# How the split query and key parts are copied into the stacked operands, and the semaphores that count those copies

A Trainium2 kernel in raw Bass, reviewed for correctness before it was run.

## The reference

~~~python
import numpy as np
import jax
import jax.numpy as jnp
def _softmax(x, axis=-1):
    return jax.nn.softmax(x, axis=axis)
def _gelu(x):
    return jax.nn.gelu(x, approximate=True)
def _silu(x):
    return jax.nn.silu(x)
def _sigmoid(x):
    return jax.nn.sigmoid(x)
def _layernorm(x, axis=-1, eps=1e-05):
    m = jnp.mean(x, axis=axis, keepdims=True)
    v = jnp.var(x, axis=axis, keepdims=True)
    return (x - m) / jnp.sqrt(v + eps)
def _scatter_add(tgt, idx, src, axis=0):
    return tgt.at[idx].add(src)
def _segment_sum(src, seg, n):
    return jax.ops.segment_sum(src, seg, n)
kernel_name = 'mk_recurrent_d1_jaxref_r8_216fce'
def setup_inputs(seed: int=0):
    np.random.seed(seed)
    _w = jnp.asarray
    def _L0_attn_setup():
        import jax, jax.numpy as jnp
        import numpy as np
        B, T, C, H = (2, 256, 256, 16)
        HD = C // H
        BASE = 10000.0
        def _rope_tables(seq_len, d):
            p = jnp.arange(d // 2, dtype=jnp.float32)
            theta = jnp.power(BASE, -2.0 ** p / d)
            pos = jnp.arange(1, seq_len + 1, dtype=jnp.float32)[:, None]
            c = pos * theta
            ang = jnp.concatenate([c, c], axis=-1)
            return (jnp.cos(ang), jnp.sin(ang))
        def _rope(x):
            d = x.shape[-1]
            cos, sin = _rope_tables(x.shape[-2], d)
            half = d // 2
            x_rot = jnp.concatenate([-x[..., half:], x[..., :half]], axis=-1)
            return x * cos + x_rot * sin
        key = jax.random.key(seed)
        k1, k2, k3 = jax.random.split(key, 3)
        x = jax.random.normal(k1, (B, T, C), dtype=jnp.float32)
        Wqkv = jax.random.normal(k2, (3 * C, C), dtype=jnp.float32) * 0.02
        bqkv = jnp.zeros((3 * C,), dtype=jnp.float32)
        Wo = jax.random.normal(k3, (C, C), dtype=jnp.float32) * 0.02
        bo = jnp.zeros((C,), dtype=jnp.float32)
        return {'x': x, 'Wqkv': Wqkv, 'bqkv': bqkv, 'Wo': Wo, 'bo': bo}
    _L0_attn_in = _L0_attn_setup()
    def _L0_ffn_setup():
        import math
        import jax, jax.numpy as jnp
        import numpy as np
        DIM = 256
        RANK = 8
        B, T = (4, 512)
        def _orthogonal(key, n):
            a = jax.random.normal(key, (n, n), dtype=jnp.float32)
            q, r = jnp.linalg.qr(a)
            q = q * jnp.sign(jnp.diagonal(r))[None, :]
            return q
        key = jax.random.key(seed)
        kx, kf = jax.random.split(key)
        x = jax.random.normal(kx, (B, T, DIM), dtype=jnp.float32)
        fkeys = jax.random.split(kf, RANK)
        factors = jnp.stack([_orthogonal(fkeys[r], DIM) * (r + 1) ** (-0.5) for r in range(RANK)])
        bias = jnp.zeros((DIM,), dtype=jnp.float32)
        return {'x': x, 'factors': factors, 'bias': bias}
    _L0_ffn_in = _L0_ffn_setup()
    _d = {'L0_attn_x': _L0_attn_in['x'], 'L0_attn_Wqkv': _L0_attn_in['Wqkv'], 'L0_attn_bqkv': _L0_attn_in['bqkv'], 'L0_attn_Wo': _L0_attn_in['Wo'], 'L0_attn_bo': _L0_attn_in['bo'], 'L0_ffn_factors': _L0_ffn_in['factors'], 'L0_ffn_bias': _L0_ffn_in['bias']}
    _x0 = _d['L0_attn_x']
    _d['L0_attn_x'] = jax.random.normal(jax.random.fold_in(jax.random.key(seed), 1), (4, 512, 256), dtype=_x0.dtype)
    del _x0
    return _d
def reference(L0_attn_x, L0_attn_Wqkv, L0_attn_bqkv, L0_attn_Wo, L0_attn_bo, L0_ffn_factors, L0_ffn_bias):
    def _L0_attn_ref(x, Wqkv, bqkv, Wo, bo):
        import jax, jax.numpy as jnp
        import numpy as np
        B, T, C, H = (2, 256, 256, 16)
        HD = C // H
        BASE = 10000.0
        def _rope_tables(seq_len, d):
            p = jnp.arange(d // 2, dtype=jnp.float32)
            theta = jnp.power(BASE, -2.0 ** p / d)
            pos = jnp.arange(1, seq_len + 1, dtype=jnp.float32)[:, None]
            c = pos * theta
            ang = jnp.concatenate([c, c], axis=-1)
            return (jnp.cos(ang), jnp.sin(ang))
        def _rope(x):
            d = x.shape[-1]
            cos, sin = _rope_tables(x.shape[-2], d)
            half = d // 2
            x_rot = jnp.concatenate([-x[..., half:], x[..., :half]], axis=-1)
            return x * cos + x_rot * sin
        b, t, c = x.shape
        qkv = x @ Wqkv.T + bqkv
        q, k, v = jnp.split(qkv, 3, axis=-1)
        def to_heads(z):
            return z.reshape(b, t, H, HD).transpose(0, 2, 1, 3)
        q, k, v = (to_heads(q), to_heads(k), to_heads(v))
        q = _rope(q)
        k = _rope(k)
        scale = 1.0 / jnp.sqrt(jnp.float32(HD))
        att = jnp.einsum('bhqd,bhkd->bhqk', q, k) * scale
        causal = jnp.tril(jnp.ones((t, t), dtype=bool))
        att = jnp.where(causal, att, -jnp.inf)
        att = jax.nn.softmax(att, axis=-1)
        y = jnp.einsum('bhqk,bhkd->bhqd', att, v)
        y = y.transpose(0, 2, 1, 3).reshape(b, t, c)
        y = y @ Wo.T + bo
        return y
    def _L0_ffn_ref(x, factors, bias):
        import math
        import jax, jax.numpy as jnp
        import numpy as np
        DIM = 256
        RANK = 8
        B, T = (4, 512)
        def _orthogonal(key, n):
            a = jax.random.normal(key, (n, n), dtype=jnp.float32)
            q, r = jnp.linalg.qr(a)
            q = q * jnp.sign(jnp.diagonal(r))[None, :]
            return q
        rank = factors.shape[0]
        mixed = jnp.einsum('btd,rde->bte', x, factors)
        mixed = mixed / math.sqrt(rank) + bias
        return mixed
    x = L0_attn_x
    xn = _layernorm(x, axis=-1)
    s = _L0_attn_ref(xn, L0_attn_Wqkv, L0_attn_bqkv, L0_attn_Wo, L0_attn_bo)
    g = _silu(_L0_ffn_ref(xn, L0_ffn_factors, L0_ffn_bias))
    x = x + s * g
    return x
_drawn_inputs = setup_inputs
def setup_inputs(seed=0):
    import zlib
    import numpy as np
    out = dict(_drawn_inputs(seed))
    spreads = {'L0_attn_bqkv': (0.0, 0.754), 'L0_attn_bo': (0.0, 0.397), 'L0_ffn_bias': (0.0, 0.8)}
    factors = {'L0_attn_Wqkv': 8.0, 'L0_attn_Wo': 4.974}
    for name, (base, spread) in spreads.items():
        noise = np.random.default_rng([zlib.crc32(name.encode()), seed]).standard_normal(out[name].shape)
        drawn = base * np.exp(spread * noise) if base else spread * noise
        out[name] = jnp.asarray(drawn.astype(out[name].dtype))
    for name, factor in factors.items():
        out[name] = (out[name] * factor).astype(out[name].dtype)
    return out
~~~

## The kernel before

This version passed the check below.

Parts that the change does not touch are left out, as marked.

~~~python
from contextlib import ExitStack
import numpy as np
import concourse.bass as bass
from concourse import mybir
ALU = mybir.AluOpType
ACT = mybir.ActivationFunctionType
AX_X = mybir.AxisListType.X
F32 = mybir.dt.float32
F32R = mybir.dt.float32r
BF16 = mybir.dt.bfloat16
P = 128
B, T, C = 4, 512, 256
H, HD = 16, 16
HALF = HD // 2
RANK = 8
QT = T // P
KC = C // P
Q_PARTS = (0, 0, 1, 1, 0, 2)
K_PARTS = (0, 1, 0, 1, 2, 0)
DOT_ROWS = len(Q_PARTS) * HD
SHIFT_ROWS = 2
ROWS = DOT_ROWS + SHIFT_ROWS
GROUPS = H // 4
PAIRS = H // 2
UNITS = 2
UH = H // UNITS
UR = P // 2
UP = PAIRS // UNITS
UG = GROUPS // UNITS
PARITIES = 2
STACKED_PARTS = (Q_PARTS, K_PARTS)
STACK_DMAS = 2 * 5
FIRST_LOW_DMAS = 2 * 2
EPS = 1e-5
MASKED = -1e30
LOWEST = -3e38
TWO_ONES = float(np.array([0x3F803F80], np.uint32).view(np.float32)[0])
SPLIT_PRODUCTS = ((0, 0), (0, 1), (1, 0))
BANKS = 7
X_SLOTS = 3
PROB_SLOTS = 3
WARM_UP = 12
VECTOR_MASKS_FROM = 1
MAX_CHUNKS = 11
EXP_CHUNKS = 5
def max_chunk(group, c):
    h = 4 * group
    if c < 4:
        return 3, [h + c]
    if c < 8:
        return 2, [h + c - 4]
    if c < 10:
        return 1, [h + 2 * (c - 8), h + 2 * (c - 8) + 1]
    return 0, [h, h + 1, h + 2, h + 3]
def exp_chunk(pair, c):
    h = 2 * pair
    if c < 2:
        return [(h + c, 0, 0)]
    if c < 4:
        return [(h + c - 2, 1, 0), (h + c - 2, 3, 3 * P)]
    return [(h, 2, 0), (h + 1, 2, 2 * P)]
def prob_place(head, key_tile):
    for c in range(EXP_CHUNKS):
        for h, j, col in exp_chunk(head // 2, c):
            if (h, j) == (head, key_tile):
                return c, col
def masked_by_vector(b, heads):
    return len(heads) == 1 or b >= VECTOR_MASKS_FROM
def timed(steps, start, end):
    return [(start + (end - start) * n / len(steps), step) for n, step in enumerate(steps)]
def attention_steps(b, u):
    s = []
    for pair in range(u * UP, (u + 1) * UP):
        before = (b * PAIRS + pair) // 2 - 1
        gb, g = before // GROUPS, before % GROUPS
        for c in range(EXP_CHUNKS):
            s.append(("scores", b, pair * EXP_CHUNKS + c))
            if before >= 0:
                s += [(kind, gb, g) for kind, at in VALUES_AT if at == (pair % 2, c)]
    return s
PROJECT = ((-3.662, 0.02), (-0.717, 1.079), (1.022, 0.935), (3.384, 0.793))
PROJECT_VG = ((-2.304, 1.225), (0.522, 0.108), (2.705, 0.662), (4.587, 0.309))
BIAS_VG = (-1.158, 0.952, 3.244, 4.658)
GATE = (-0.703, 1.602, 3.428, 5.081)
OUTPUT = (2.433, 4.424, 6.547)
END_TURN_Y = 7.577
ATTENTION = ((-0.004, 1), (1, 1.974), (1.974, 2.886), (2.886, 4), (4, 5), (5, 5.984), (5.984, 6.995),
             (6.995, 8))
MAXIMA = ((-1.425, -0.524), (-0.483, 0.51), (0.599, 1.599), (1.577, 2.484), (2.496, 3.536), (3.623, 4.456),
          (4.498, 5.46), (5.424, 6.61))
VALUES_AT = (("values", (0, 2)), ("take_o", (0, 2)), ("turn_o", (1, 0)))
CHAIN_FIRST = (("stats", 0, -0.365), ("rstd", 0, -0.15), ("normalise", 0, -0.1), ("turn_x", 0, 0),
               ("turn_x", 1, 0.072), ("project_qk", 0, 0.156), ("project_qk", 1, 0.25), ("rotate", 0, 0.315),
               ("high", 0, 0.377), ("project_qk", 2, 0.342), ("rest", 0, 0.434), ("middle", 0, 0.422),
               ("project_qk", 3, 0.559), ("low", 0, 0.6), ("stack", 0, 0.715), ("rotate", 1, 0.65),
               ("high", 1, 0.718), ("rest", 1, 0.792), ("middle", 1, 0.818), ("low", 1, 0.861),
               ("stack", 1, 0.893), ("split_gate", 0, 0.61))
CHAIN_SECOND = (("stats", 0, -2.7182), ("rstd", 0, -2.649), ("normalise", 0, -2.708), ("turn_x", 0, -0.019),
                ("turn_x", 1, 0.028), ("project_qk", 0, 0.181), ("project_qk", 1, 0.191), ("rotate", 0, 0.462),
                ("high", 0, 0.408), ("rest", 0, 0.536), ("middle", 0, 0.579), ("low", 0, 0.583),
                ("stack", 0, 1.197), ("project_qk", 2, 0.658), ("project_qk", 3, 0.666), ("rotate", 1, 0.713),
                ("high", 1, 0.961), ("rest", 1, 0.972), ("middle", 1, 1.158), ("low", 1, 1.327),
                ("stack", 1, 1.207))
CHAIN = (("stats", 0, -0.508), ("rstd", 0, -0.599), ("normalise", 0, -0.459), ("turn_x", 0, -0.019),
         ("turn_x", 1, 0.01), ("project_qk", 0, 0.181), ("project_qk", 1, 0.191), ("rotate", 0, 0.414),
         ("high", 0, 0.46), ("rest", 0, 0.558), ("middle", 0, 0.65), ("low", 0, 0.931), ("stack", 0, 0.918),
         ("project_qk", 2, 0.658), ("project_qk", 3, 0.666), ("rotate", 1, 0.836), ("high", 1, 0.898),
         ("rest", 1, 0.961), ("middle", 1, 1.158), ("low", 1, 1.15), ("stack", 1, 1.36))
def plan():
    steps = []
    for b in range(B):
        start, span = PROJECT[b]
        chain = (CHAIN_FIRST, CHAIN_SECOND, CHAIN)[min(b, 2)]
        steps += [(start + span * share, (kind, b, i)) for kind, i, share in chain]
        steps.append((start - 0.8 * span if b >= X_SLOTS else -9.0, ("load", b, 0)))
        start, span = PROJECT_VG[b]
        steps += timed([("project_vg", b, t) for t in range(QT)], start, start + span)
        steps.append((BIAS_VG[b], ("bias_vg", b, 0)))
        steps += [(GATE[b], (kind, b, 0)) for kind in ("gate_tanh", "gate")]
        for u in range(UNITS):
            unit = UNITS * b + u
            n = UG * MAX_CHUNKS
            start, end = MAXIMA[unit]
# ... lines 124 to 130 left out
    steps.append((END_TURN_Y, ("turn_y", b, 0)))
    steps += [(UNITS * B + n, (kind, b, half)) for n, (kind, half) in enumerate((
        ("begin_o", 0), ("begin_o", 1), ("end_values", 0), ("end_values", 1), ("end_take", 0), ("end_take", 1),
        ("end_turn_o", 0), ("end_turn_o", 1), ("end_turn_y", 0), ("end_turn_y", 1),
        ("project_o", 0), ("project_o", 1)))]
    return [step for _, step in sorted(steps, key=lambda s: s[0])]
RING_KINDS = ("turn_x", "project_qk", "project_vg", "maxima", "shift", "scores", "turn_o", "turn_y", "project_o",
              "end_turn_o", "end_turn_y")
def block_kernel(nc, x, wqk, bqk, wv, wo, factors, bias_rows, cos, sin, out):
    steps = plan()
    seen, nth, ring_order = {}, {}, []
    for step in steps:
# ... lines 143 to 147 left out
        if step[0] == "begin_o":
            ring_order.append(("project_o",) + step[1:])
    ring_place = {step: n for n, step in enumerate(ring_order)}
    def count(kind, b, i=0):
        return nth[(kind, b, i)]
    with ExitStack() as ctx:
        def sb(name, shape, dt=F32):
            return ctx.enter_context(nc.sbuf_tensor(name, shape, dt))
        def bank(name):
            return ctx.enter_context(nc.psum_tensor(name, [P, 512], F32))
        def sem(name):
            return ctx.enter_context(nc.semaphore(name))
# ... lines 160 to 176 left out
        xnT = sb("xnT", [P, 2, KC, T], F32R)
        rotated = [sb(f"rotated{u}", [P, 2, T]) for u in range(UNITS)]
        by_sin = sb("by_sin", [P, 2, T])
        parts = sb("parts", [P, 2, 3, 2, T], BF16)
        qk = [[sb(f"stack_{n}{i}", [P, H, T], BF16) for n in "qk"] for i in range(2)]
        vaug = sb("vaug", [P, 2, QT, H, HD + 1])
        gate = sb("gate", [P, 2, QT, C])
        rowmax = sb("rowmax", [P, QT, H])
        shift = sb("shift", [UH, SHIFT_ROWS, T], BF16)
        probs = sb("probs", [P, PROB_SLOTS, EXP_CHUNKS, T])
        oT = sb("oT", [P, T])
        rden = sb("rden", [P, QT, 4])
        y = sb("y", [P, QT, C])
        yT = sb("yT", [P, 2, KC, T], F32R)
        result = sb("result", [P, 2, 2, C])
        stage = probs[:, :, :, :].rearrange("p a c t -> p (a c t)")
        fac_end = KC * RANK * C
        fac = stage[:, 0:fac_end].rearrange("p (k r e) -> p k r e", k=KC, r=RANK)
        raw_qk = stage[:, fac_end:fac_end + KC * 4 * P].rearrange("p (k n) -> p k n", k=KC)
        raw_v, raw_o = (stage[:, a:a + KC * C].rearrange("p (k n) -> p k n", k=KC)
                        for a in (fac_end + KC * 4 * P, fac_end + KC * (4 * P + C)))
        o_ps = bank("o_ps")
        ring_ps = [bank(f"ring_ps{i}") for i in range(BANKS)]
        s_weights = sem("weights_loaded")
        s_vweights = sem("vg_weights_loaded")
        s_first_x = [sem(f"first_x_loaded{i}") for i in range(2)]
        s_x = [sem(f"x_loaded{i}") for i in range(X_SLOTS)]
        s_consts = sem("constants_built")
        s_pool_own = sem("pool_own")
        s_dve_own = sem("dve_own")
        s_ones = sem("value_ones_set")
        s_k_ones = sem("stack_ones_set")
        s_fac = sem("factors_loaded")
        s_bias = sem("bias_loaded")
        s_factors = sem("factors_summed")
        s_split_high = sem("weights_high")
        s_split = sem("weights_split")
        s_high_x = sem("xnT_high_ready")
        s_high_end = sem("end_yT_high_ready")
        s_high_y = sem("yT_high_ready")
        done_pe = {k: sem(f"pe_{k}") for k in RING_KINDS + ("values", "end_values")}
        taken = {k: sem(f"taken_{k}") for k in RING_KINDS + ("take_o", "end_values")}
        s_moments = sem("moments_ready")
        s_rstd = sem("rstd_ready")
        s_xn = sem("xn_ready")
        s_rotated = sem("rotated_ready")
        s_high = sem("high_ready")
        s_rest = sem("rest_ready")
        s_middle = sem("middle_ready")
        s_low = sem("low_ready")
        s_placed = [sem("high_placed"), sem("middle_placed")]
        s_first_low = sem("first_low_placed")
        s_stack = [[sem(f"stacked{i}_{u}") for u in range(UNITS)] for i in range(PARITIES)]
        s_shift_high = sem("shift_high_ready")
        s_shift = [[sem(f"shift_stacked{i}_{u}") for u in range(UNITS)] for i in range(PARITIES)]
        s_values = sem("values_ready")
        s_gate_z = sem("gate_argument_ready")
        s_gate_t = sem("gate_tanh_ready")
        s_gate = sem("gate_ready")
        s_result = sem("result_ready")
        s_gated = sem("output_gated")
        s_last_result = sem("last_result_ready")
        s_out = [sem(f"out_stored{i}") for i in range(2)]
        x_v = x.rearrange("b (t p) c -> b p t c", p=P)
        out_v = out.rearrange("b (t p) c -> b p t c", p=P)
        def ring_bank(step):
            return ring_ps[ring_place[step] % BANKS]
        def wait_bank(pe, step):
            n = ring_place[step] - BANKS
            if n >= 0:
                before = ring_order[n]
                pe.wait_ge(taken[before[0]], nth[before])
        block = ctx.enter_context(nc.Block())
        def wait_stack(eng, b, u):
            if (b, u) == (0, 0):
                eng.wait_ge(s_first_low, 16 * FIRST_LOW_DMAS)
            in_other_queue = FIRST_LOW_DMAS if (b % PARITIES, u) == (0, 0) else 0
            eng.wait_ge(s_stack[b % PARITIES][u], 16 * (STACK_DMAS * (b // PARITIES + 1) - in_other_queue))
        def place(eng, b, u, n, part):
            kept, signal = (("high", s_high), ("middle", s_middle), ("low", s_low))[part]
            eng.wait_ge(signal, count(kept, b, u))
            row = STACKED_PARTS[n].index(part) * HD
            if part < 2:
                signal_of_place = s_placed[part]
            else:
                signal_of_place = s_stack[b % PARITIES][u] if (b, u) != (0, 0) else s_first_low
            for half in range(2):
                eng.dma_start(qk[b % PARITIES][n][row + half * HALF:row + (half + 1) * HALF,
                                                  u * UH:(u + 1) * UH, :],
                              parts[n * UR:(n + 1) * UR, u, part, half, :]
                              ).then_inc(signal_of_place, 16)
        @block.sync
        def _(sp):
            for half in range(2):
                tiles = slice(half * QT // 2, (half + 1) * QT // 2)
                sp.dma_start(xbuf[:, 0, tiles], x_v[0, :, tiles]).then_inc(s_first_x[half], 16)
            sp.dma_start(raw_qk, wqk.rearrange("(k p) n -> p k n", p=P)).then_inc(s_weights, 16)
            sp.dma_start(bqk_sb[:], bqk).then_inc(s_weights, 16)
            sp.dma_start(cos_t[:], cos).then_inc(s_weights, 16)
            sp.dma_start(sin_t[:], sin).then_inc(s_weights, 16)
            sp.dma_start(raw_v, wv.rearrange("(k p) n -> p k n", p=P)).then_inc(s_vweights, 16)
            sp.dma_start(raw_o, wo.rearrange("(k p) n -> p k n", p=P)).then_inc(s_vweights, 16)
            for k in range(KC):
                sp.dma_start(fac[:, k], factors[:, k * P:(k + 1) * P, :].rearrange("r p e -> p r e")
                             ).then_inc(s_fac, 16)
            sp.dma_start(bias_sb[:], bias_rows).then_inc(s_bias, 16)
            for kind, b, i in steps:
                if kind == "load" and b > 0:
                    if b >= X_SLOTS:
                        sp.wait_ge(s_result, count("project_o", b - X_SLOTS, 1))
                    sp.dma_start(xbuf[:, b % X_SLOTS], x_v[b]).then_inc(s_x[b % X_SLOTS], 16)
                elif kind == "stack":
                    if b >= PARITIES:
                        sp.wait_ge(done_pe["scores"], count("scores", b - PARITIES, (i + 1) * UP * EXP_CHUNKS - 1))
                    stacked = s_stack[b % PARITIES][i]
                    def repeat(n, part):
                        sp.wait_ge(s_placed[part], 4 * 16 * (UNITS * b + i + 1))
                        stack = qk[b % PARITIES][n][:, i * UH:(i + 1) * UH, :]
                        first, *others = (g * HD for g, held in enumerate(STACKED_PARTS[n]) if held == part)
                        for row in others:
                            sp.dma_start(stack[row:row + HD], stack[first:first + HD]).then_inc(stacked, 16)
                    place(sp, b, i, 0, 0)
                    place(sp, b, i, 1, 0)
                    place(sp, b, i, 0, 1)
                    place(sp, b, i, 1, 1)
                    repeat(0, 0)
                    repeat(1, 0)
                    if (b, i) != (0, 0):
                        place(sp, b, i, 0, 2)
                        place(sp, b, i, 1, 2)
                    repeat(0, 1)
                    repeat(1, 1)
                elif kind == "project_o":
                    if b == B - 1:
                        sp.wait_ge(s_last_result, i + 1)
                    else:
                        sp.wait_ge(s_result, count(kind, b, i))
                    sp.dma_start(out_v[b, :, 2 * i:2 * i + 2, :], result[:, i]).then_inc(s_out[i], 16)
            for i in range(2):
                sp.wait_ge(s_out[i], 16 * B)
        products = [(k, parts_of) for k in range(KC) for parts_of in SPLIT_PRODUCTS]
        def end_bank(half):
            return ring_bank(("end_values", B - 1, 1)) if half else o_ps
        def value_products(pe, ps, b, group, start, end):
            for j in range((end - 1) // P + 1):
                first = max(j * P, start)
                for s in range(4):
                    h = 4 * group + s
                    c, col = prob_place(h, j)
                    slot = (b * PAIRS + h // 2) % PROB_SLOTS
                    mm = pe.matmul(ps[32 * s:32 * s + HD + 1, first:end], vaug[:, b % 2, j, h, :],
                                   probs[:, slot, c, col + first - j * P:col + end - j * P],
                                   start=(j == 0), stop=((j + 1) * P >= end))
            return mm
        def output_products(pe, ps, i, some):
            for n, (k, (a, m)) in enumerate(some):
                for s in range(2):
                    t = 2 * i + s
                    mm = pe.matmul(ps[:, s * C:(s + 1) * C], yT[:, a, k, t * P:(t + 1) * P], wo_sb[:, m, k, :],
                                   start=(k == 0 and n == 0 and s == 0),
                                   stop=(k == KC - 1 and n == len(some) - 1 and s == 1))
            return mm
        @block.tensor
        def _(pe):
            pe.wait_ge(s_consts, 3)
            for _ in range(WARM_UP):
                pe.matmul(ring_ps[BANKS - 1][:, :], ident_bf[:], later_k[:], start=True, stop=True)
            for step in steps:
                kind, b, i = step
                if kind in RING_KINDS:
                    if step != ("project_o", B - 1, i):
                        wait_bank(pe, step)
                    ps = ring_bank(step)
                if kind == "turn_x":
                    pe.wait_ge(s_xn, count("normalise", b))
                    for t in range(QT):
                        mm = pe.transpose(ps[:, t * P:(t + 1) * P], xn[:, t, i * P:(i + 1) * P], ident[:])
                    mm.then_inc(done_pe[kind], 1)
                elif kind == "project_qk":
                    if b == 0 and i == 0:
                        pe.wait_ge(s_split, 1)
                    pe.wait_ge(taken["turn_x"], count("turn_x", b, KC - 1))
                    for n, (k, (a, m)) in enumerate(products):
                        mm = pe.matmul(ps[:, :], wqk_sb[:, a, k, i * P:(i + 1) * P], xnT[:, m, k, :],
                                       start=(n == 0), stop=(n == len(products) - 1))
                    mm.then_inc(done_pe[kind], 1)
                elif kind == "project_vg":
                    if b == 0 and i == 0:
                        pe.wait_ge(s_split, 4)
                    for n, (k, (a, m)) in enumerate(products):
                        mm = pe.matmul(ps[:, :], xnT[:, a, k, i * P:(i + 1) * P], wvg_sb[:, m, k, :],
                                       start=(n == 0), stop=(n == len(products) - 1))
                    mm.then_inc(done_pe[kind], 1)
                elif kind == "maxima":
# ... lines 371 to 374 left out
                    width = (tile + 1) * P
                    for s, h in enumerate(heads):
                        mm = pe.matmul(ps[:, s * width:(s + 1) * width],
                                       qk[b % 2][0][0:DOT_ROWS, h, tile * P:(tile + 1) * P],
                                       qk[b % 2][1][0:DOT_ROWS, h, 0:width],
                                       start=(s == 0),
                                       stop=(s == len(heads) - 1 and masked_by_vector(b, heads)))
                    if not masked_by_vector(b, heads):
                        diagonal = ps[:, 0:len(heads) * width].rearrange("p (h k) -> p h k", k=width)[:, :, tile * P:]
                        later = later_k[:, T - P:].unsqueeze(1).broadcast_to([P, len(heads), P])
                        mm = pe.matmul(diagonal, ident_bf[:], later, start=False, stop=True)
                    mm.then_inc(done_pe[kind], 1)
                elif kind == "shift":
                    pe.wait_ge(taken["maxima"], count("maxima", b, (i + 1) * UG * MAX_CHUNKS - 1))
                    for t in range(QT):
                        mm = pe.transpose(ps[0:UH, t * P:(t + 1) * P], rowmax[:, t, i * UH:(i + 1) * UH], ident[:])
                    mm.then_inc(done_pe[kind], 1)
                elif kind == "scores":
                    if i % (UP * EXP_CHUNKS) == 0:
                        unit = i // (UP * EXP_CHUNKS)
                        pe.wait_ge(s_shift[b % PARITIES][unit], 16 * SHIFT_ROWS * (b // PARITIES + 1))
                        if b == 0 and unit == 0:
                            pe.wait_ge(s_k_ones, PARITIES)
                    blocks = exp_chunk(i // EXP_CHUNKS, i % EXP_CHUNKS)
                    for n, (h, j, col) in enumerate(blocks):
                        pe.matmul(ps[:, col:col + T - j * P],
                                  qk[b % 2][1][0:ROWS, h, j * P:(j + 1) * P],
                                  qk[b % 2][0][0:ROWS, h, j * P:T], start=(n == 0), stop=False)
                    if len(blocks) == 1:
                        diagonal = ps[:, 0:P]
                    else:
                        step_c = blocks[1][2] // P
                        diagonal = ps[:, :].rearrange("p (n q) -> p n q", q=P)[:, 0:step_c + 1:step_c, :]
                    own = ident_bf[:].unsqueeze(1).broadcast_to([P, len(blocks), P])
                    mm = pe.matmul(diagonal, later_k[:, T - P:], own, start=False, stop=True)
                    mm.then_inc(done_pe[kind], 1)
# ... lines 411 to 420 left out
                elif kind == "end_values":
                    if i == 0:
                        pe.wait_ge(taken["scores"], B * PAIRS * EXP_CHUNKS)
                        pe.wait_ge(taken["take_o"], B * GROUPS - 1)
                    else:
                        wait_bank(pe, step)
                    value_products(pe, end_bank(i), b, GROUPS - 1, i * T // 2, (i + 1) * T // 2
# ... lines 428 to 448 left out
                elif kind == "begin_o":
                    wait_bank(pe, ("project_o", b, i))
                    pe.wait_ge(taken["turn_y"], count("turn_y", b, 0))
                    output_products(pe, ring_bank(("project_o", b, i)), i, products[:len(SPLIT_PRODUCTS)])
                elif kind == "project_o":
                    if b < B - 1:
                        pe.wait_ge(taken["turn_y"], count("turn_y", b, KC - 1))
                    else:
                        pe.wait_ge(taken["end_turn_y"], i + 1)
                    rest = products[len(SPLIT_PRODUCTS):] if b == B - 1 else products
                    output_products(pe, ps, i, rest).then_inc(done_pe[kind], 1)
        weight_splits = [(raw_qk, wqk_sb[:]), (raw_v, wvg_sb[:, :, :, 0:C]), (raw_o, wo_sb[:]),
                         (fac[:, :, 0, :], wvg_sb[:, :, :, C:])]
        def rotary_step(eng, kind, b, i):
            if kind == "rotate":
                eng.wait_ge(taken["project_qk"], count("project_qk", b, 2 * i + 1))
                eng.tensor_tensor(rotated[i][:, 0, :], rotated[i][:, 0, :], by_sin[:, 1, :], ALU.subtract)
                eng.tensor_tensor(rotated[i][:, 1, :], rotated[i][:, 1, :], by_sin[:, 0, :], ALU.add
                                  ).then_inc(s_rotated, 1)
            elif kind == "rest":
                eng.wait_ge(s_high, count("high", b, i))
                eng.tensor_tensor(rotated[i][:], rotated[i][:], parts[:, i, 0], ALU.subtract
                                  ).then_inc(s_rest, 1)
            else:
                eng.wait_ge(s_middle, count("middle", b, i))
                eng.tensor_tensor(parts[:, i, 2], rotated[i][:], parts[:, i, 1], ALU.subtract
                                  ).then_inc(s_low, 1)
        def normalise(eng, b):
            eng.wait_ge(s_rstd, count("rstd", b))
            if b > 0:
                eng.wait_ge(done_pe["turn_x"], count("turn_x", b - 1, KC - 1))
                if b > 1:
                    eng.wait_ge(s_gate, b - 1)
            for t in range(QT):
                last = eng.tensor_scalar(xn[:, t, :], xbuf[:, b % X_SLOTS, t, :], moments[:, t, 0:1],
                                         rstd[:, t:t + 1], ALU.subtract, ALU.mult)
            last.then_inc(s_xn, 1)
        @block.vector
        def _(dve):
# ... lines 488 to 496 left out
            for step in steps:
# ... lines 498 to 512 left out
                elif kind == "end_turn_o":
                    dve.wait_ge(done_pe[kind], i + 1)
                    tiles = slice(i * QT // 2, (i + 1) * QT // 2)
                    o = ps[:, :].rearrange("p (t h d) -> p t h d", t=QT, h=4)[:, tiles]
                    after(dve.reciprocal(rden[:, tiles], o[:, :, :, HD]))
                    dve.tensor_tensor(y[:, tiles, C - 4 * HD:].rearrange("p t (h d) -> p t h d", h=4),
                                      o[:, :, :, 0:HD],
                                      rden[:, tiles].unsqueeze(3).broadcast_to([P, QT // 2, 4, HD]), ALU.mult
                                      ).then_inc(taken[kind], 1)
                elif kind == "end_turn_y":
                    dve.wait_ge(s_high_end, i + 1)
                    half = slice(i * T // 2, (i + 1) * T // 2)
                    dve.tensor_tensor(yT[:, 1, KC - 1, half], ps[:, half], yT[:, 0, KC - 1, half].bitcast(F32),
                                      ALU.subtract).then_inc(taken[kind], 1)
                if kind == "stats":
# ... lines 528 to 539 left out
                elif kind == "normalise":
                    normalise(dve, b)
                    if b > 0:
                        continue
                    dve.memset(vaug[:, :, :, :, HD:HD + 1], 1.0).then_inc(s_ones, 1)
                    split_low(0)
                elif kind == "split_gate":
# ... lines 547 to 561 left out
                elif kind == "maxima":
# ... lines 563 to 570 left out
                    if masked_by_vector(b, heads):
                        for s, h in enumerate(heads):
                            scores = ps[:, s * width:(s + 1) * width]
                            last = dve.tensor_tensor_reduce(scores, scores, later_k[:, T - width:], 1.0, LOWEST,
                                                            ALU.add, ALU.max, rowmax[:, tile, h:h + 1])
                    else:
                        last = dve.tensor_reduce(rowmax[:, tile, heads[0]:heads[0] + len(heads)],
                                                 ps[:, 0:len(heads) * width].rearrange("p (h k) -> p h k", k=width),
                                                 AX_X, ALU.max)
                    last.then_inc(taken[kind], 1)
                elif kind == "shift":
                    dve.wait_ge(s_shift_high, count(kind, b, i))
                    dve.scalar_tensor_tensor(out=shift[:, 1, :], in0=ps[0:UH, :], scalar=-1.0,
                                             in1=shift[:, 0, :], op0=ALU.mult, op1=ALU.subtract
                                             ).then_inc(taken[kind], 1)
                elif kind == "turn_o":
# ... lines 587 to 590 left out
                    o = ps[:, :].rearrange("p (t h d) -> p t h d", t=QT, h=4)
                    after(dve.reciprocal(rden[:], o[:, :, :, HD]))
                    dve.tensor_tensor(y[:, :, 4 * HD * i:4 * HD * (i + 1)].rearrange("p t (h d) -> p t h d", h=4),
                                      o[:, :, :, 0:HD],
                                      rden[:].unsqueeze(3).broadcast_to([P, QT, 4, HD]), ALU.mult
                                      ).then_inc(taken[kind], 1)
                    if n < B * GROUPS:
                        dve.wait_ge(taken[kind], n)
                elif kind == "project_o":
# ... lines 600 to 604 left out
                    if b < B - 1:
                        bias_o = bias_sb[:, 2 * C:].unsqueeze(1).broadcast_to([P, 2, C])
                        dve.tensor_tensor(result[:, i], out_ps, bias_o, ALU.add).then_inc(taken[kind], 1)
                    else:
                        dve.wait_ge(s_gate, b + 1)
                        tiles = slice(2 * i, 2 * i + 2)
                        dve.tensor_tensor(result[:, i], out_ps, gate[:, b % 2, tiles, :], ALU.mult
                                          ).then_inc(taken[kind], 1)
# ... lines 613 to 616 left out
        def _(act):
# ... lines 618 to 622 left out
            for step in steps:
# ... lines 624 to 636 left out
                elif kind == "high":
                    n = count(kind, b, i)
                    act.wait_ge(s_rotated, n)
                    if b > 0:
                        wait_stack(act, b - 1, i)
                    act.activation(parts[:, i, 0], rotated[i][:], ACT.Copy).then_inc(s_high, 1)
                elif kind == "split_gate":
                    act.wait_ge(s_factors, 1)
                    split_high(3)
                elif kind == "middle":
                    act.wait_ge(s_rest, count(kind, b, i))
                    act.activation(parts[:, i, 1], rotated[i][:], ACT.Copy).then_inc(s_middle, 1)
                elif kind == "project_vg":
                    act.wait_ge(done_pe[kind], count(kind, b, i))
                    if b >= 2 and i == 0:
                        act.wait_ge(done_pe["values"], (b - 1) * GROUPS)
                        act.wait_ge(s_result, count("project_o", b - 2, 1))
                    act.activation(vaug[:, b % 2, i, :, 0:HD], ps[:, 0:C].rearrange("p (h d) -> p h d", h=H), ACT.Copy)
                    act.activation(gate[:, b % 2, i, :], ps[:, C:2 * C], ACT.Copy, scale=float(RANK) ** -0.5
                                   ).then_inc(taken[kind], 1)
# ... lines 657 to 660 left out
                elif kind == "scores":
# ... lines 662 to 668 left out
                    act.activation(probs[:, pair % PROB_SLOTS, i % EXP_CHUNKS, :],
                                   ps[:, :], ACT.Exp, scale=float(HD) ** -0.5
                                   ).then_inc(taken[kind], 1)
                elif kind == "shift":
                    n = count(kind, b, i)
                    act.wait_ge(done_pe[kind], n)
                    if n > 1:
                        old_b, old_unit = divmod(n - 2, UNITS)
                        act.wait_ge(s_shift[old_b % PARITIES][old_unit],
                                    16 * SHIFT_ROWS * (old_b // PARITIES + 1))
                    act.activation(shift[:, 0, :], ps[0:UH, :], ACT.Copy, scale=-1.0).then_inc(s_shift_high, 1)
                    act.wait_ge(taken["shift"], n)
                    for r in range(SHIFT_ROWS):
                        act.dma_start(qk[b % PARITIES][0][DOT_ROWS + r:DOT_ROWS + r + 1, i * UH:(i + 1) * UH, :],
                                      shift[:, r, :]).then_inc(s_shift[b % PARITIES][i], 16)
                elif kind == "take_o":
                    n = count(kind, b, i)
# ... lines 686 to 689 left out
                elif kind == "end_take":
                    act.wait_ge(done_pe["end_values"], i + 1)
                    if i == 0:
                        act.wait_ge(done_pe["turn_o"], B * GROUPS - 1)
                    half = slice(i * T // 2, (i + 1) * T // 2)
                    act.activation(oT[:, half], end_bank(i)[:, half], ACT.Copy).then_inc(taken["end_values"], 1)
                elif kind == "end_turn_y":
                    act.wait_ge(done_pe[kind], i + 1)
                    half = slice(i * T // 2, (i + 1) * T // 2)
                    act.activation(yT[:, 0, KC - 1, half], ps[:, half], ACT.Copy).then_inc(s_high_end, 1)
                elif kind == "turn_y":
                    act.wait_ge(done_pe[kind], count(kind, b, i))
# ... lines 702 to 705 left out
        def _(pool):
# ... lines 707 to 720 left out
            def set_up():
                pool.wait_ge(s_fac, 16 * KC)
                half = RANK // 2
                while half > 1:
                    after(pool.tensor_tensor(fac[:, :, 0:half, :], fac[:, :, 0:half, :],
                                             fac[:, :, half:2 * half, :], ALU.add))
                    half //= 2
                pool.tensor_tensor(fac[:, :, 0, :], fac[:, :, 0, :], fac[:, :, 1, :],
                                   ALU.add).then_inc(s_factors, 1)
            def set_ones():
# ... lines 731 to 733 left out
                for n in range(PARITIES):
                    pool.memset(qk[n][1][DOT_ROWS:ROWS, :, :].bitcast(F32), TWO_ONES).then_inc(s_k_ones, 1)
                    pool.wait_ge(s_k_ones, n + 1)
            for kind, b, i in steps:
# ... lines 738 to 782 left out
def rope_tables():
# ... lines 784 to 786 left out
    angle = (np.tile(np.repeat(theta, UH), 2)[:, None] * pos[None, :]).astype(np.float32)
    return np.cos(angle.astype(np.float64)).astype(np.float32), np.sin(angle.astype(np.float64)).astype(np.float32)
def kernel(L0_attn_x, L0_attn_Wqkv, L0_attn_bqkv, L0_attn_Wo, L0_attn_bo, L0_ffn_factors, L0_ffn_bias):
# ... lines 790 to 808 left out
    args = [nc.dram_tensor(n, a.shape, mybir.dt.from_np(a.dtype), kind="ExternalInput").ap()
            for n, a in arrays.items()]
    out = nc.dram_tensor("out", (B, T, C), F32, kind="ExternalOutput").ap()
# ... lines 812 to 814 left out
~~~

## The change

The stacked bf16 operands `qk` hold six 16-row blocks per head, and several blocks repeat the same high, middle or low part. The earlier version copied each part once from `parts` and then duplicated it inside the stack with a second round of DMAs, which had to wait for the first. The new version copies every block straight from `parts`, so no DMA depends on another DMA. The `s_placed` semaphores go away, and all copies of a unit count on one `s_stack` semaphore, except the four low copies of unit (0, 0), which count on `s_first_low`.

~~~diff
--- before.py
+++ after.py
@@ -28,9 +28,10 @@
 UP = PAIRS // UNITS
 UG = GROUPS // UNITS
 PARITIES = 2
 STACKED_PARTS = (Q_PARTS, K_PARTS)
-STACK_DMAS = 2 * 5
+PLACES = len(Q_PARTS) * 2
+STACK_DMAS = 2 * PLACES
 FIRST_LOW_DMAS = 2 * 2
 EPS = 1e-5
 MASKED = -1e30
 LOWEST = -3e38
@@ -65,8 +66,10 @@
             if (h, j) == (head, key_tile):
                 return c, col
 def masked_by_vector(b, heads):
     return len(heads) == 1 or b >= VECTOR_MASKS_FROM
+def stack_rows(place):
+    return slice(place * HALF, (place + 1) * HALF)
 def timed(steps, start, end):
     return [(start + (end - start) * n / len(steps), step) for n, step in enumerate(steps)]
 def attention_steps(b, u):
     s = []
@@ -223,9 +226,8 @@
         s_high = sem("high_ready")
         s_rest = sem("rest_ready")
         s_middle = sem("middle_ready")
         s_low = sem("low_ready")
-        s_placed = [sem("high_placed"), sem("middle_placed")]
         s_first_low = sem("first_low_placed")
         s_stack = [[sem(f"stacked{i}_{u}") for u in range(UNITS)] for i in range(PARITIES)]
         s_shift_high = sem("shift_high_ready")
         s_shift = [[sem(f"shift_stacked{i}_{u}") for u in range(UNITS)] for i in range(PARITIES)]
@@ -254,18 +256,15 @@
             eng.wait_ge(s_stack[b % PARITIES][u], 16 * (STACK_DMAS * (b // PARITIES + 1) - in_other_queue))
         def place(eng, b, u, n, part):
             kept, signal = (("high", s_high), ("middle", s_middle), ("low", s_low))[part]
             eng.wait_ge(signal, count(kept, b, u))
-            row = STACKED_PARTS[n].index(part) * HD
-            if part < 2:
-                signal_of_place = s_placed[part]
-            else:
-                signal_of_place = s_stack[b % PARITIES][u] if (b, u) != (0, 0) else s_first_low
-            for half in range(2):
-                eng.dma_start(qk[b % PARITIES][n][row + half * HALF:row + (half + 1) * HALF,
-                                                  u * UH:(u + 1) * UH, :],
-                              parts[n * UR:(n + 1) * UR, u, part, half, :]
-                              ).then_inc(signal_of_place, 16)
+            placed = s_first_low if (b, u, part) == (0, 0, 2) else s_stack[b % PARITIES][u]
+            for product, held in enumerate(STACKED_PARTS[n]):
+                if held == part:
+                    for half in range(2):
+                        eng.dma_start(qk[b % PARITIES][n][stack_rows(2 * product + half), u * UH:(u + 1) * UH, :],
+                                      parts[n * UR:(n + 1) * UR, u, part, half, :]
+                                      ).then_inc(placed, 16)
         @block.sync
         def _(sp):
             for half in range(2):
                 tiles = slice(half * QT // 2, (half + 1) * QT // 2)
@@ -287,26 +286,12 @@
                     sp.dma_start(xbuf[:, b % X_SLOTS], x_v[b]).then_inc(s_x[b % X_SLOTS], 16)
                 elif kind == "stack":
                     if b >= PARITIES:
                         sp.wait_ge(done_pe["scores"], count("scores", b - PARITIES, (i + 1) * UP * EXP_CHUNKS - 1))
-                    stacked = s_stack[b % PARITIES][i]
-                    def repeat(n, part):
-                        sp.wait_ge(s_placed[part], 4 * 16 * (UNITS * b + i + 1))
-                        stack = qk[b % PARITIES][n][:, i * UH:(i + 1) * UH, :]
-                        first, *others = (g * HD for g, held in enumerate(STACKED_PARTS[n]) if held == part)
-                        for row in others:
-                            sp.dma_start(stack[row:row + HD], stack[first:first + HD]).then_inc(stacked, 16)
-                    place(sp, b, i, 0, 0)
-                    place(sp, b, i, 1, 0)
-                    place(sp, b, i, 0, 1)
-                    place(sp, b, i, 1, 1)
-                    repeat(0, 0)
-                    repeat(1, 0)
-                    if (b, i) != (0, 0):
-                        place(sp, b, i, 0, 2)
-                        place(sp, b, i, 1, 2)
-                    repeat(0, 1)
-                    repeat(1, 1)
+                    for part in range(3):
+                        if (b, i, part) != (0, 0, 2):
+                            place(sp, b, i, 0, part)
+                            place(sp, b, i, 1, part)
                 elif kind == "project_o":
                     if b == B - 1:
                         sp.wait_ge(s_last_result, i + 1)
                     else:
~~~

## The check

The check is the build for the chip, then a run in the instruction-level simulator with its race detector on. The run must end, and the outputs must be finite and agree with the reference within bounds. The ways it can end:

A. it passes
B. a data race: two accesses to the same memory (SBUF, PSUM or DRAM) that nothing orders, a PSUM bank conflict among them
C. a semaphore race: a wait that different increments can meet, or an increment or clear that is not ordered with a wait and can change what the wait sees
D. deadlock or hang: instructions wait on each other for ever, whether the build finds the cycle, the simulator stops, or the run times out
E. NaN or inf turns up in an output or on the way
F. wrong values: finite, but they differ from the reference by more than the check allows
G. a read of memory that was never written or still holds another tile's data, or an access out of bounds
H. the build refuses the kernel: no space, an operand or instruction that the hardware rules do not allow, or a check of the builder such as low-precision accumulation
I. the chip stops the program with an error

## The review, before the run

**Increment counts against waits.** `Q_PARTS = (0, 0, 1, 1, 0, 2)` has three highs, two middles and one low. `K_PARTS = (0, 1, 0, 1, 2, 0)` has the same numbers.
- `place` issues two half-copies per matching product. High gives 6 DMAs for q and 6 for k, middle gives 4 and 4, low gives 2 and 2, so 24 in all.
- `PLACES = len(Q_PARTS) * 2` is 12 and `STACK_DMAS = 2 * PLACES` is 24, which agrees.
- For unit (0, 0) the low part goes to `s_first_low` with 4 DMAs, equal to `FIRST_LOW_DMAS`. `s_stack[0][0]` therefore gets 20 at b=0 and 24 more at b=2.
- `wait_stack` asks for 16·(24−4)=320 at b=0 and 16·(48−4)=704 at b=2, which are exact totals.
- The other three semaphores reach 384 and 768, also exact.

**First low copy on another queue.** SP skips it with `if (b, i, part) != (0, 0, 2)`, and `placed` selects `s_first_low` under the same condition. The signature of `place` is unchanged, so the unseen caller still issues rows 80–95 for q (product 5) and 64–79 for k (product 4). Each semaphore keeps a single issuing queue.

**Can a later round meet an earlier wait?** Round b+2 on `s_stack[b % 2][u]` cannot start until `s_high` for b+2.
- ACT signals that only after `wait_stack(act, b + 1, u)`, and before that it passed `wait_stack(act, b, u)` for `high` of b+1.
- PE's wait comes before its scores of b, and SP waits on `done_pe["scores"]` for the last score of the unit in b.
- Both waiters are therefore past the old total before new increments exist.

**Reuse of `parts`.** The DMAs now read the high part three times and the middle part twice.
- The next writer, `high`, runs after `wait_stack(act, b - 1, i)`. That wait now counts every reader directly, where earlier some were covered only through `s_placed`.
- `middle` follows `high` in ACT order, and `low` waits on `s_middle`, so both inherit the order.
- `rest` and `low` only read the high and middle parts while the copies run.

**Reuse of `qk`.** For b ≥ 2 the `done_pe["scores"]` wait precedes every copy of the unit on SP. PE had already waited for the earlier copies, so write-after-read and write-after-write are both ordered. Within one unit the 24 destinations are disjoint. No DMA now reads what another DMA wrote, which removes the only hazard that `s_placed` guarded.

**Rows and shapes.** `stack_rows(2 * product + half)` starts at 16·product + 8·half, the same row as the old `row + half * HALF`. The last slice ends at 96 = `DOT_ROWS`, so the shift rows and ones rows 96–97 are untouched. Each copy moves [64, 512] into [8, 8, 512], the same shape as the earlier first copies. A repeated block holds the bytes the old duplicate held, so numerics do not move. Every row read by `qk[...][0:DOT_ROWS]` is written.

**Deadlock.** SP waits on `s_high`, `s_middle` and `s_low` in the order in which they are produced, as before, and loses its waits on its own DMAs. No new cross-engine wait appears.

**Build.** No operand form is new, two semaphores are dropped, and a unit adds only a handful of DMAs (24 against 18). Descriptor counts are far below the 65,535 per engine that the Trainium skill's page "DMA: Bandwidth & Descriptors" gives.

**Least trusted place.** The omitted lines rank lowest: the PE `maxima` wait, the caller of the first low copy, and any leftover mention of `s_placed`. In the shown code `s_placed` served only `place` and `repeat`. Its old target, `4 * 16 * (UNITS * b + i + 1)`, was fully met by SP's own copies, so another incrementer is implausible. The shown ACT wait on a stack goes through `wait_stack`, which follows `STACK_DMAS`.

Chances: A 94%, B 2%, C 1%, D 1%, E 0.3%, F 0.7%, G 0.3%, H 0.5%, I 0.2%.

Forecast: A

## The result

The version passed the check. It also gave the right result on a Trainium2 chip.

## Which parts matter

Each of these was run through the same check:

- the change without its part at lines 227 to 227 (from `s_placed = [sem("high_placed"), sem("middle_placed")]`) of the kernel before: passed the check

## Why

The change is safe because the new counts are exact and every remaining reader and writer in the printed code is ordered, by a wait on the full count or on a compute engine's signal.

**Counts.** High appears three times in `Q_PARTS` and three times in `K_PARTS`, middle twice in each, low once in each. With two halves per block, a unit issues 12 + 8 + 4 = 24 DMAs, and `STACK_DMAS = 2 * PLACES` is 24. For unit (0, 0) the four low copies count on `s_first_low`, so `s_stack[0][0]` receives 20 increments of 16, or 320, in its first round. `wait_stack` subtracts `in_other_queue` and asks for 320 at b=0 and 704 at b=2. The other three semaphores reach 384 and 768.

Two slips would have broken this; neither was run.
- With `STACK_DMAS` left at `2 * 5`, a wait of 160 could pass while 14 of the 24 copies were still open. `high` of the next batch could then overwrite `parts` under a copy.
- Without the subtraction, the wait on unit (0, 0) that the `high` step (1, 0) on ACT makes through `wait_stack` would ask for 384 on a semaphore that had 320. That step stands in ACT order before `high` (2, 0). SP's copies for b=2, the next to raise that semaphore, wait for `high` (2, 0), so neither side could move.

**Who issues the first low copies.** SP skips them with `if (b, i, part) != (0, 0, 2)`, and `placed` picks `s_first_low` under the same condition. Had `placed` not picked it, the four increments would have gone to the wrong semaphore and left `s_first_low` short of 64; had SP not skipped them, the copies would have been issued twice. Not run.

**Reuse of `parts`.** Each part is now the source of up to six DMAs per operand. `high` calls `wait_stack(act, b - 1, i)` before it writes, and that total includes every one of those reads. `middle` follows on ACT through `s_rest`, and `low` waits on `s_middle`.

**Reuse of `qk`.** For b ≥ 2, SP first waits on `done_pe["scores"]` for the unit's last score step two batches earlier. The destinations within a unit are disjoint: `stack_rows(2 * product + half)` covers rows 0 to 95 once each and leaves rows 96 and 97 to the shifts and ones.

**The wait that was dropped.** `s_placed` protected the duplicates, which read from `qk` what an earlier DMA had written. It also carried the completion of the first high and middle copies to the waits on `s_stack`, since those copies did not count there; now they do. All copies now read `parts`, whose writers are compute engines with their own signals, and `place` waits on those signals. Removing `s_placed` while keeping `repeat` would have left a DMA reading rows that another DMA might still be writing. Not run.

**What the runs decide.** The version passed the check and gave the right result on a chip. The run that kept the `s_placed` declaration also passed, so dropping those two semaphores is only tidying. No run isolates the new `STACK_DMAS`, the condition on the first low copies, or the loop over products. Those explanations rest on reading. The caller of the first low copies and the start of the PE `maxima` step lie in omitted lines. Whether the change saves time is not shown.

## On a chip

The chip result is shown and is right, but one correct run does not by itself prove an ordering for every timing. The ordering rests on the code, which waits for full totals, and on the Trainium skill's page "DMA: Bandwidth & Descriptors", which says that an intermediate value of a DMA semaphore does not tell which bytes have landed.

## The review in hindsight

The review forecast A and was right. The step that decided it was counting `place` per part, 12 + 8 + 4 = 24, and setting that against `STACK_DMAS` and the `in_other_queue` correction. That gave 320 and 704 for unit (0, 0), and 384 and 768 elsewhere, so the waits were exact.

The second useful step was naming what `s_placed` had guarded: a DMA that reads what another DMA wrote. With that read gone, this use of the wait was accounted for. The phrase "the only hazard that `s_placed` guarded" is too strong, since `s_placed` also covered the first copies' reads of `parts`; the review says so itself under the reuse of `parts`.

The review also showed that an old wait cannot be met by a later round, by following ACT from `wait_stack(act, b, u)` to the `high` of b+2; for PE it relied on a wait in omitted lines. Another phrase is loose: "`rest` and `low` only read the high and middle parts" is true of those two parts, but `low` also writes part 2. That write is ordered through `s_middle`, as the preceding sentence of the review says, so the conclusion stands.

## What to carry to other kernels

When a change alters how many DMAs count on a semaphore, recount them from the data that drives the loop and compare every wait with the total, including any increments sent to another semaphore in the first trip. When a wait between DMAs is removed, find each access that it ordered, directly or through later waits, and confirm that the access is gone or ordered in another way. The Trainium skill's page "DMA: Bandwidth & Descriptors" says that two DMAs on one queue are not ordered by the queue, so a copy chained on another copy needs a completion wait, while copies taken from one compute-written source need the writer's signal for that read, beside whatever wait the reuse of their destination needs. Extra readers of that source must also be ordered before its next write, directly or through other waits.
